# A change to a kernel

A Trainium2 kernel in raw Bass. Each change is traced through the code before it is run; then its result is given, and at the end why.

## The inputs

The reference program's inputs, by name, type and shape:

~~~text
x: float32 [16, 256, 512]
ctx_512: float32 [16, 256, 256]
fside_BxSxS_0: float32 [16, 256, 256]
L0_xattn_a_ln1_g: float32 [512]
L0_xattn_a_ln1_b: float32 [512]
L0_xattn_a_ln2_g: float32 [256]
L0_xattn_a_ln2_b: float32 [256]
L0_xattn_a_Wq: float32 [512, 512]
L0_xattn_a_bq: float32 [512]
L0_xattn_a_Wk: float32 [256, 512]
L0_xattn_a_bk: float32 [512]
L0_xattn_a_Wv: float32 [256, 512]
L0_xattn_a_bv: float32 [512]
L0_xattn_a_Wo: float32 [512, 512]
L0_xattn_a_bo: float32 [512]
L0_xattn_v_ln1_g: float32 [512]
L0_xattn_v_ln1_b: float32 [512]
L0_xattn_v_ln2_g: float32 [256]
L0_xattn_v_ln2_b: float32 [256]
L0_xattn_v_Wq: float32 [512, 512]
L0_xattn_v_bq: float32 [512]
L0_xattn_v_Wk: float32 [256, 512]
L0_xattn_v_bk: float32 [512]
L0_xattn_v_Wv: float32 [256, 512]
L0_xattn_v_bv: float32 [512]
L0_xattn_v_Wo: float32 [512, 512]
L0_xattn_v_bo: float32 [512]
L0_xattn_ln_g: float32 [512]
L0_xattn_ln_b: float32 [512]
L0_xattn_fc_W: float32 [512, 512]
L0_xattn_fc_b: float32 [512]
~~~

## The kernel

This version passes the check below. Parts that the changes do not touch are left out, as marked.

~~~python
from contextlib import ExitStack
import concourse.bass as bass
from concourse import mybir
F32 = mybir.dt.float32
F32R = mybir.dt.float32r
ALU = mybir.AluOpType
ACT = mybir.ActivationFunctionType
AX_X = mybir.AxisListType.X
P = 128
EPS = 1e-5
MODS = ("a", "v")
VECTORS = [((m, n), f"L0_xattn_{MODS[m]}_{n}") for m in (0, 1) for n in ("ln1_g", "ln2_g", "ln2_b", "bq", "bk", "bv")]
VECTORS += [(n, f"L0_xattn_{n}") for n in ("ln_g", "ln_b")]
def build(nc, a):
    B, S, D = a["x"].shape
    D2 = a["ctx_512"].shape[2]
    E = a["L0_xattn_a_Wq"].shape[1]
    DC, EC, D2C = D // P, E // P, D2 // P
    T = S // P
    TILES = 2 * T
    PAIRS = B // 2
    ROWS = TILES * P
    SCALE = float(E) ** -0.5
# ... lines 24 to 28 left out
    def par(m, name):
        return a[f"L0_xattn_{MODS[m]}_{name}"]
    ctx = ExitStack()
    with ctx:
        def sb(name, shape, dt=F32, stack=ctx):
            return stack.enter_context(nc.sbuf_tensor(name, shape, dt))
        def sem(name):
            return ctx.enter_context(nc.semaphore(name))
        prod = [ctx.enter_context(nc.psum_tensor(f"prod{k}", [P, 512], F32)) for k in range(4)]
        turn = [ctx.enter_context(nc.psum_tensor(f"turn{k}", [P, 512], F32)) for k in range(4)]
# ... lines 39 to 50 left out
        u_col = sb("u_col", [P, 2, D2C])
        w_row = sb("w_row", [P, 2, D])
        r0 = sb("r0", [P, TILES, 2])
        r0_scratch = sb("r0_scratch", [P, 2, D2C + EC])
        one_128th = sb("one_128th", [P, 1])
        minus_half = sb("minus_half", [P, TILES])
# ... lines 57 to 78 left out
        z1 = sb("z1", [P, TILES, D])
        z2 = sb("z2", [P, 2, TILES, D2])
        probs = sb("probs", [P, 2, 2, T, S])
        y = sb("y", [P, TILES, D])
        yn = sb("yn", [P, 2, D])
        first = ExitStack()
        WqT = [sb(f"WqT{m}", [P, EC, D], stack=first) for m in (0, 1)]
        w_diag = sb("w_diag", [P, 2, DC, P], stack=first)
        vec_rows = sb("vec_rows", [64, P], stack=first)
        w_scratch = sb("w_scratch", [P, D2 + 1], stack=first)
        norm_rows = sb("norm_rows", [P, 2, 2 * D + 2 * D2 + 1], stack=first)
        M_scaled = sb("M_scaled", [P, 2, DC, D2], stack=first)
        WkT = [sb(f"WkT{m}", [P, EC, D2 + 1], stack=first) for m in (0, 1)]
        first.close()
        z2r_hi = sb("z2r_hi", [P, 2, TILES, D2], F32R)
        z2r_lo = sb("z2r_lo", [P, 2, TILES, D2], F32R)
        z1T_hi = sb("z1T_hi", [P, DC, ROWS], F32R)
        z1T_lo = sb("z1T_lo", [P, DC, ROWS], F32R)
        z2T_hi = sb("z2T_hi", [P, 2, D2C, ROWS], F32R)
        z2T_lo = sb("z2T_lo", [P, 2, D2C, ROWS], F32R)
        tT_hi = sb("tT_hi", [P, 2, D2C, ROWS], F32R)
        tT_lo = sb("tT_lo", [P, 2, D2C, ROWS], F32R)
        second = ExitStack()
        bo_v = sb("bo_v", [P, D], stack=second)
        b2_rows = sb("b2_rows", [P, 2, D2], stack=second)
        scratch = sb("scratch", [P, D2], stack=second)
        fcW_b = sb("fcW_b", [P, DC, D], stack=second)
        Wo = [sb(f"Wo{m}", [P, EC, D], stack=second) for m in (0, 1)]
        second.close()
        WvT = [x_res[:, 2 * m:2 * m + 2, :].rearrange("p n d -> p (n d)").rearrange("p (c e) -> p c e", c=EC)
               for m in (0, 1)]
        fcW = y
        WA_scaled_sb = yn
        WqT_b1 = probs[:].rearrange("p b m t s -> p (b m t s)").rearrange("p (c e) -> p c e", c=EC)
        cT_hi = sb("cT_hi", [P, 2, 2, D2C, S], F32R)
        cT_lo = sb("cT_lo", [P, 2, 2, D2C, S], F32R)
        share_hi = sb("share_hi", [P, 4, 512], F32R)
        share_lo = sb("share_lo", [P, 4, 512], F32R)
        vec_at, NVEC = {}, 0
        for key, name in VECTORS:
            vec_at[key] = (NVEC, a[name].shape[0] // P)
            NVEC += vec_at[key][1]
        def vec_cols(key):
            at, c = vec_at[key]
            return vec[:, at:at + c]
        def col(kind, m, k0=0, k1=4):
            at = (kind * 2 + m) * 4
            return cols[:, at + k0:at + k1]
        r0_cols = cols[:, 32:34]
        u_b2 = cols[:, 34:36]
        G1S, BQ, W, BV = range(4)
        b1_row, g1_row = [[norm_rows[:, m, k * D:(k + 1) * D] for m in (0, 1)] for k in (0, 1)]
        g2_row = [norm_rows[:, m, 2 * D:2 * D + D2] for m in (0, 1)]
        b2_one_row = [norm_rows[:, m, 2 * D + D2:2 * D + 2 * D2 + 1] for m in (0, 1)]
        ld = {k: sem(k + "_loaded") for k in ("vec", "WqT1", "WkT0", "WkT1", "WvT0", "WvT1", "Wo0", "Wo1", "b2_rows", "fc_b",
                                              "fcW", "norm_rows0", "norm_rows1", "rows")}
# ... lines 135 to 141 left out
        g1s_ready = sem("g1s_ready")
        products = sem("products")
        sums = sem("sums")
        bq_cols = sem("bq_cols")
        w_dots = sem("w_dots")
        diag_ready = sem("diag_ready")
        r0_parts = sem("r0_parts")
        r0_full = sem("r0_full")
        r0_ready = sem("r0_ready")
# ... lines 151 to 156 left out
        M_full = sem("M_full")
# ... lines 158 to 161 left out
        u_full = sem("u_full")
        u_ready = sem("u_ready")
# ... lines 164 to 187 left out
        zx_full, zx_hi, zx_lo = sem("zx_full"), sem("zx_hi"), sem("zx_lo")
# ... lines 189 to 214 left out
        def wait(eng, s, pair, per, n):
            v = pair * per + n
            if not isinstance(v, int) or v > 0:
                eng.wait_ge(s, v)
        def passes(hi_l, lo_l, hi_r, lo_r):
            return ((hi_l, hi_r), (hi_l, lo_r), (lo_l, hi_r))
        def steps(program):
            def run(eng):
                program(-1, False, True, True)
                program(0, True, True, True)
                with eng.Fori(1, PAIRS - 2) as i:
                    program(i, True, True, True)
                program(PAIRS - 2, True, True, False)
                program(PAIRS - 1, True, False, False)
            return run
        block = ctx.enter_context(nc.Block())
        @block.sync
        def _(sp):
            def load_x(p):
                for b in (0, 1):
                    sp.dma_start(x_in[:, b * T:(b + 1) * T, :].rearrange("p t d -> p (t d)"),
                                 x_rows[p, :, b, :]).then_inc(x_loaded, 16)
            def load_ctx(p, m):
                sp.dma_start(z2[:, m, :, :].rearrange("p (b t) d -> p b (t d)", b=2),
                             ctx_rows[m][p, :, :, :]).then_inc(ctx_loaded[m], 16)
            def load_res(p):
                for b in (0, 1):
                    sp.dma_start(x_res[:, b * T:(b + 1) * T, :].rearrange("p t d -> p (t d)"),
                                 x_rows[p, :, b, :]).then_inc(res_loaded, 16)
            def weight(dst, src, s):
                sp.dma_start(dst[:], src.rearrange("(c p) n -> p c n", p=P)).then_inc(s, 16)
            def row(dst, src, s):
                sp.dma_start(dst, src[None, :].to_broadcast([P, src.shape[0]])).then_inc(s, 16)
            sp.dma_start(vec_rows[0:NVEC, :], a["vectors"]).then_inc(ld["vec"], 16)
            weight(WkT[0], a["WkT0"], ld["WkT0"])
# ... lines 250 to 272 left out
            def body(i, back, front, norms):
                X, Y, Z = i, i + 1, i + 2
# ... lines 275 to 308 left out
        def _(pe):
            def mm(out, l, r, start, stop):
                return nc.tensor.matmul(out, l, r, start=start, stop=stop)
# ... lines 312 to 314 left out
            for m in (0, 1):
                pe.wait_ge(ld[f"WkT{m}"], 16)
                for j in range(DC):
                    k = m * DC + j
                    if j % 2 == 0 and j // 2 < len(ld[f"WqT{m}"]):
                        pe.wait_ge(ld[f"WqT{m}"][j // 2], 16)
                    if k >= 4:
                        pe.wait_ge(M_scaled_done, k - 3)
                        pe.wait_ge(w_dots, k - 3)
                    for e in range(EC):
                        last = mm(prod[k % 4][:, 0:D2 + 1], WqT[m][:, e, j * P:(j + 1) * P], WkT[m][:, e, :],
                                  e == 0, e == EC - 1)
                    last.then_inc(M_full, 1)
            pe.wait_ge(vec_ready, 1)
            pe.wait_ge(ones_ready, 1)
            def key_term(m):
                pe.wait_ge(M_scaled_done, DC + 3 + m)
                pe.wait_ge(w_dots, DC + 3 + m)
                pe.wait_ge(bq_cols, m + 1)
                for j in range(D2C):
                    for e in range(EC):
                        last = mm(prod[2 + m][:, j:j + 1], WkT[m][:, e, j * P:(j + 1) * P], col(BQ, m, e, e + 1),
                                  e == 0, e == EC - 1)
                last.then_inc(u_full, 1)
            for m in (0, 1):
                pe.wait_ge(diag_ready, m + 1)
# ... lines 341 to 343 left out
                if m == 0:
                    key_term(0)
            def row_terms():
                pe.wait_ge(r0_parts, 6)
                mm(prod[3][:, D2C:D2C + 2], ones[:], r0_cols, True, True).then_inc(r0_full, 1)
            def output_weights():
                for m in (0, 1):
                    pe.wait_ge(ld[f"WvT{m}"], 16)
                    pe.wait_ge(ld[f"Wo{m}"], 16)
                    for j in range(D2C):
                        k = m * D2C + j
                        wait(pe, zc_lo, 0, 4, k + 1)
                        for e in range(EC):
                            last = mm(turn[k][:], WvT[m][:, e, j * P:(j + 1) * P], Wo[m][:, e, :], e == 0, e == EC - 1)
                        last.then_inc(WA_full, 1)
            def constant_rows():
                wait(pe, exp_done, 0, 8, 2)
                pe.wait_ge(row_sums, 2 * EC)
                mm(prod[0][:], ones[:], c_row[:], True, True).then_inc(rows_full, 1)
                wait(pe, exp_done, 0, 8, 4)
                pe.wait_ge(f_parts, 2)
                mm(prod[1][:], ones[:], f_row[:], True, False)
                mm(prod[1][:], ones[:], fcW_b[:, 0, :], False, False)
                mm(prod[1][:], ones[:], fcW_b[:, 1, :], False, True).then_inc(rows_full, 1)
            def body(i, back, front, norms):
                X, Y = i, i + 1
                def turn_z1(k):
                    if k == 0 and back:
                        wait(pe, z1_ready, Y, 4, 4)
                    if not back and k >= 2:
                        pe.wait_ge(w_ready, k - 1)
                    wait(pe, pt_lo, X, 4, k + 1)
                    for n in range(TILES):
                        if k == 0 and not back:
                            pe.wait_ge(z1_ready, n + 1)
                        last = nc.tensor.transpose(turn[k][:, n * P:(n + 1) * P], z1[:, n, k * P:(k + 1) * P], ident[:])
                    last.then_inc(zx_full, 1)
                def context(k):
                    b, m = divmod(k, 2)
                    wait(pe, pt_lo, X, 4, k + 1)
                    wait(pe, out_ready, X - 1, 4, k + 1)
                    if isinstance(i, int) and i == 0 and k < 2:
                        pe.wait_ge(rows_ready, k + 1)
                    if b == 0:
                        wait(pe, z2r_lo_done, X, 2, m + 1)
                    for j in range(D2C):
                        for kt in range(T):
                            l = (z2r_hi[:, m, b * T + kt, j * P:(j + 1) * P], z2r_lo[:, m, b * T + kt, j * P:(j + 1) * P])
                            r = (share_hi[:, k, kt * S:(kt + 1) * S], share_lo[:, k, kt * S:(kt + 1) * S])
                            for q, (ll, rr) in enumerate(passes(*l, *r)):
                                last = mm(prod[k][:, j * S:(j + 1) * S], ll, rr, kt == 0 and q == 0,
                                          kt == T - 1 and q == 2)
                    last.then_inc(c_full, 1)
                def project(k):
                    m, j = divmod(k, D2C)
                    if back:
                        wait(pe, c_lo, X, 4, k + 1)
                    elif k < 2:
                        pe.wait_ge(M_lo_done[0], DC)
                    else:
                        pe.wait_ge(M_lo_done[1], DC)
                        pe.wait_ge(u_ready, 2)
                        pe.wait_ge(r0_ready, 1)
                    for c in range(DC):
                        if k == 0:
                            wait(pe, zx_lo, Y, 4, c + 1)
                        l = (M_hi[:, m, c, j * P:(j + 1) * P], M_lo[:, m, c, j * P:(j + 1) * P])
                        for q, (ll, rr) in enumerate(passes(*l, z1T_hi[:, c, :], z1T_lo[:, c, :])):
                            last = mm(prod[k][:], ll, rr, c == 0 and q == 0, c == DC - 1 and q == 2)
                    last.then_inc(t_full, 1)
                def turn_z2(k):
                    m, j = divmod(k, D2C)
                    wait(pe, z2_ready, Y, 8, 4 * m + 4)
                    wait(pe, zx_lo, Y, 4, k + 1)
                    for n in range(TILES):
                        last = nc.tensor.transpose(turn[k][:, n * P:(n + 1) * P], z2[:, m, n, j * P:(j + 1) * P], ident[:])
                    last.then_inc(zc_full, 1)
                def output(n):
# ... lines 422 to 428 left out
                    for m in (0, 1):
                        for j in range(D2C):
                            l = (cT_hi[:, b, m, j, t * P:(t + 1) * P], cT_lo[:, b, m, j, t * P:(t + 1) * P])
                            for q, (ll, rr) in enumerate(passes(*l, WA_hi[:, m, j, :], WA_lo[:, m, j, :])):
                                last = mm(prod[n][:], ll, rr, (m, j, q) == (0, 0, 0), (m, j, q) == (1, D2C - 1, 2))
                    last.then_inc(f_full, 1)
                def scores(k):
# ... lines 436 to 450 left out
                def turn_y(n):
                    wait(pe, yn_ready, X, 4, n + 1)
                    if front:
                        wait(pe, zc_lo, Y, 4, n + 1)
                    for c in range(DC):
                        last = nc.tensor.transpose(turn[n][:, c * P:(c + 1) * P], yn[:, n % 2, c * P:(c + 1) * P], ident[:])
                    last.then_inc(yt_full, 1)
                def linear(n):
                    wait(pe, yt_lo, X, 4, n + 1)
                    if front:
                        wait(pe, exp_done, Y, 8, 2 * n + 2)
                    for c in range(DC):
                        l = (share_hi[:, n, c * P:(c + 1) * P], share_lo[:, n, c * P:(c + 1) * P])
                        for q, (ll, rr) in enumerate(passes(*l, fc_hi[:, c, :], fc_lo[:, c, :])):
                            last = mm(prod[n][:], ll, rr, c == 0 and q == 0, c == DC - 1 and q == 2)
                    last.then_inc(h_full, 1)
                def turn_probs(k):
# ... lines 468 to 471 left out
                    else:
                        pe.wait_ge(WA_scaled, k + 1)
                        pe.wait_ge(row_sums, 2 * EC)
                    for kt in range(T):
                        for t in range(T):
                            last = nc.tensor.transpose(turn[k][:, kt * S + t * P:kt * S + (t + 1) * P],
                                                       probs[:, b, m, t, kt * P:(kt + 1) * P], ident[:])
                    last.then_inc(pt_full, 1)
                for k in range(4):
                    if front:
                        turn_z1(k)
                    if back:
                        context(k)
                if not back:
                    key_term(1)
                if front:
                    for k in range(4):
                        project(k)
                        turn_z2(k)
                        if not back and k == 0:
                            row_terms()
                for n in range(4):
                    if back:
                        output(n)
                        if n >= 2:
                            turn_y(n - 2)
                if not front:
                    linear(0)
                for k in range(4):
                    if front:
                        scores(k)
                    if back and k in (1, 2):
                        turn_y(k + 1)
                if not back:
                    output_weights()
                for n in range(4):
# ... lines 508 to 514 left out
                if front:
                    turn_probs(3)
                if not back:
                    constant_rows()
            steps(body)(pe)
        @block.scalar
        def _(act):
            def hi(out, in_, **kw):
                return nc.scalar.activation(out, in_, ACT.Identity if "bias" in kw else ACT.Copy, **kw)
            def hi_M(m, j):
                act.wait_ge(M_scaled_done, m * DC + j + 1)
                hi(M_hi[:, m, j, :], M_scaled[:, m, j, :]).then_inc(M_hi_done, 1)
            def sum_products(m):
                act.wait_ge(products, m + 1)
                for e in range(EC):
                    nc.scalar.activation(WqT_b1[:, e, :], WqT_b1[:, e, :], ACT.Copy,
                                         accum_out=col(BQ, m, e, e + 1)).then_inc(sums, 1)
            def diagonals(m):
                for j in range(DC):
                    act.wait_ge(w_dots, m * DC + j + 1)
                    last = hi(w_diag[:, m, j, :], ident[:], scale=col(W, m, j, j + 1))
                last.then_inc(diag_ready, 1)
            act.wait_ge(ident_ready, 1)
            hi_M(0, 0)
            hi_M(0, 1)
            sum_products(0)
            hi_M(0, 2)
            hi_M(0, 3)
            diagonals(0)
            for j in range(DC):
                hi_M(1, j)
            diagonals(1)
            sum_products(1)
            def hi_fc():
                act.wait_ge(ld["fcW"], 16)
                for c in range(DC):
                    hi(fc_hi[:, c, :], fcW[:, c, :], scale=vec_cols("ln_g")[:, c:c + 1]).then_inc(fc_hi_done, 1)
            def hi_WA():
                for m in (0, 1):
                    for j in range(D2C):
                        k = m * D2C + j
                        act.wait_ge(WA_full, k + 1)
                        if k >= 2:
                            act.wait_ge(WA_lo_done, k - 1)
                        hi(WA_scaled_sb[:, k % 2, :], turn[k][:],
                           scale=vec_cols((m, "ln2_g"))[:, j:j + 1]).then_inc(WA_scaled, 1)
                        act.wait_ge(WA_scaled, k + 1)
                        hi(WA_hi[:, m, j, :], WA_scaled_sb[:, k % 2, :]).then_inc(WA_hi_done, 1)
            def rows_c_f():
                for k, row in enumerate((c_row, f_row)):
                    act.wait_ge(rows_full, k + 1)
                    nc.scalar.activation(row[:], prod[k][:], ACT.Copy).then_inc(rows_ready, 1)
            def body(i, back, front, norms):
                X, Y = i, i + 1
                def sum_product(k):
                    n, m = divmod(k, 2)
                    slot = probs[:, k % 4 // 2, k % 2, :, :].rearrange("p t s -> p (t s)")
                    wait(act, r_product, Y, 8, k + 1)
                    nc.scalar.activation(slot, slot, ACT.Copy, accum_out=r_sum[:, n, m:m + 1]).then_inc(r_summed, 1)
                def hi_y(n):
                    wait(act, yt_full, X, 4, n + 1)
                    hi(share_hi[:, n, :], turn[n][:]).then_inc(yt_hi, 1)
                def exp(k):
                    b, m = divmod(k, 2)
                    wait(act, bias_ready, Y, 4, k + 1)
                    for t in range(T):
                        nc.scalar.activation(probs[:, b, m, t, :], prod[k][:, t * S:(t + 1) * S], ACT.Exp,
                                             bias=exp_bias[:, b, m, t:t + 1],
                                             accum_out=exp_sum[:, b, m, t:t + 1]).then_inc(exp_done, 1)
                def normalise(k):
                    b, m = divmod(k, 2)
                    wait(act, inv_ready, Y, 4, k + 1)
                    for t in range(T):
                        nc.scalar.activation(probs[:, b, m, t, :], probs[:, b, m, t, :], ACT.Copy,
                                             scale=exp_inv[:, b, m, t:t + 1]).then_inc(probs_ready, 1)
                for k in range(4):
                    if front:
                        wait(act, zx_full, Y, 4, k + 1)
                        hi(z1T_hi[:, k, :], turn[k][:]).then_inc(zx_hi, 1)
                    if back:
                        b, m = divmod(k, 2)
                        wait(act, c_full, X, 4, k + 1)
                        hi(cT_hi[:, b, m, :, :].rearrange("p j s -> p (j s)"), prod[k][:]).then_inc(c_hi, 1)
                    if back and front and k >= 2:
                        sum_product(2 * k - 4)
                        sum_product(2 * k - 3)
                if not back:
                    for k in range(4):
                        sum_product(k)
                if front:
                    for k in range(4):
                        m, j = divmod(k, D2C)
                        if j == 0:
                            wait(act, z2_ready, Y, 8, 4 * m + 4)
                            hi(z2r_hi[:, m, :, :].rearrange("p n d -> p (n d)"),
                               z2[:, m, :, :].rearrange("p n d -> p (n d)")).then_inc(z2r_hi_done, 1)
                        wait(act, t_full, Y, 4, k + 1)
                        hi(tT_hi[:, m, j, :], prod[k][:], bias=u_col[:, m, j:j + 1]).then_inc(t_hi, 1)
                        wait(act, zc_full, Y, 4, k + 1)
                        hi(z2T_hi[:, m, j, :], turn[k][:]).then_inc(zc_hi, 1)
                        sum_product(k + 4)
                if back:
                    for n in range(3):
                        hi_y(n)
                if not back:
                    hi_fc()
                if front:
# ... lines 622 to 624 left out
                if front:
# ... lines 626 to 631 left out
                    normalise(3)
                    if not back:
                        hi_WA()
                    for k in range(4):
                        wait(act, pt_full, Y, 4, k + 1)
                        hi(share_hi[:, k, :], turn[k][:]).then_inc(pt_hi, 1)
                    if not back:
                        rows_c_f()
            steps(body)(act)
        @block.vector
        def _(dve):
            def lo(out, in_, h):
                return nc.vector.tensor_tensor(out, in_, h.bitcast(F32), ALU.subtract)
            def lo_scaled(out, in_, s, h):
                return nc.vector.scalar_tensor_tensor(out, in_, s, h.bitcast(F32), ALU.mult, ALU.subtract)
            def x_bn_stats(p):
                wait(dve, x_loaded, p, 32, 32)
                for n in range(TILES):
                    nc.vector.bn_stats(x_bn[:, n, :], x_in[:, n, :]).then_inc(x_bn_done, 1)
            def x_bn_wait(p):
                wait(dve, x_bn_done, p, 4, 4)
            def x_bn_aggr():
                for n in range(TILES):
                    nc.vector.bn_aggr(x_mv[:, n, :], x_bn[:, n, :]).then_inc(x_stats, 1)
            def norm_x(p, n):
                wait(dve, x_rstd_done, p, 1, 1)
                nc.vector.tensor_scalar(z1[:, n, :], x_in[:, n, :], x_mv[:, n, 0:1], x_rstd[:, n:n + 1],
                                        ALU.subtract, ALU.mult).then_inc(z1_ready, 1)
            def ctx_bn_stats(p, m):
                wait(dve, ctx_loaded[m], p, 16, 16)
                for n in range(TILES):
                    nc.vector.bn_stats(ctx_bn[:, m, n, :], z2[:, m, n, :]).then_inc(ctx_bn_done, 1)
            def ctx_bn_wait(p, m):
                wait(dve, ctx_bn_done, p, 8, 4 * m + 4)
            def ctx_bn_aggr(m):
                for n in range(TILES):
                    nc.vector.bn_aggr(ctx_mv[:, m, n, :], ctx_bn[:, m, n, :]).then_inc(ctx_stats, 1)
            def norm_ctx(p, m):
                wait(dve, ctx_rstd_done, p, 2, m + 1)
                for n in range(TILES):
                    nc.vector.tensor_scalar(z2[:, m, n, :], z2[:, m, n, :], ctx_mv[:, m, n, 0:1],
                                            ctx_rstd[:, m, n:n + 1], ALU.subtract, ALU.mult).then_inc(z2_ready, 1)
            nc.vector.memset(ones[:], 1.0).then_inc(ones_ready, 1)
            dve.wait_ge(vec_turned, 1)
            nc.vector.tensor_copy(vec[:, 0:NVEC], turn[3][:, 0:NVEC]).then_inc(vec_ready, 1)
            dve.wait_ge(vec_ready, 1)
            for m in (0, 1):
                nc.vector.tensor_scalar(col(G1S, m), vec_cols((m, "ln1_g")), SCALE, None, ALU.mult).then_inc(g1s_ready, 1)
            dve.wait_ge(g1s_ready, 2)
            def lo_M(j):
                dve.wait_ge(M_hi_done, DC + j + 1)
                lo(M_lo[:, 1, j, :], M_scaled[:, 1, j, :], M_hi[:, 1, j, :]).then_inc(M_lo_done[1], 1)
            for k in range(2 * DC):
                m, j = divmod(k, DC)
                dve.wait_ge(ld[f"norm_rows{m}"], 16)
                dve.wait_ge(M_full, k + 1)
                nc.vector.scalar_tensor_tensor(M_scaled[:, m, j, :], prod[k % 4][:, 0:D2], col(G1S, m, j, j + 1),
                                               g2_row[m], ALU.mult, ALU.mult).then_inc(M_scaled_done, 1)
                if k > 0:
                    dve.wait_ge(w_dots, k)
                nc.vector.tensor_tensor_reduce(w_scratch[:], prod[k % 4][:, 0:D2 + 1], b2_one_row[m], 1.0, 0.0, ALU.mult,
                                               ALU.add, col(W, m, j, j + 1)).then_inc(w_dots, 1)
                if k == 3:
                    x_bn_stats(0)
                    x_bn_wait(0)
                    x_bn_aggr()
            def w_rows(m):
                dve.wait_ge(w_full, m + 1)
                nc.vector.scalar_tensor_tensor(w_row[:, m, :], turn[2 + m][:], SCALE, g1_row[m], ALU.mult,
                                               ALU.mult).then_inc(w_ready, 1)
            w_rows(0)
            for n in range(TILES):
                norm_x(0, n)
            w_rows(1)
            ctx_bn_stats(0, 0)
            ctx_bn_wait(0, 0)
            ctx_bn_aggr(0)
            dve.wait_ge(w_ready, 2)
            def key_terms():
                for m in (0, 1):
                    dve.wait_ge(u_full, m + 1)
                    nc.vector.scalar_tensor_tensor(u_col[:, m, :], prod[2 + m][:, 0:D2C], SCALE, vec_cols((m, "ln2_g")),
                                                   ALU.mult, ALU.mult).then_inc(u_ready, 1)
                    nc.vector.tensor_tensor_reduce(r0_scratch[:, m, 0:D2C], prod[2 + m][:, 0:D2C], vec_cols((m, "ln2_b")),
                                                   1.0, 0.0, ALU.mult, ALU.add, u_b2[:, m:m + 1]).then_inc(r0_parts, 1)
                    nc.vector.tensor_tensor_reduce(r0_scratch[:, m, D2C:D2C + EC], col(BQ, m), vec_cols((m, "bk")),
                                                   1.0, 0.0, ALU.mult, ALU.add, r0_cols[:, m:m + 1]).then_inc(r0_parts, 1)
                dve.wait_ge(r0_parts, 4)
                nc.vector.tensor_tensor(r0_cols, r0_cols, u_b2, ALU.add).then_inc(r0_parts, 2)
            def row_terms():
                dve.wait_ge(r0_full, 1)
                for n in range(TILES):
                    last = nc.vector.tensor_scalar(r0[:, n, :], prod[3][:, D2C:D2C + 2], SCALE, None, ALU.mult)
                last.then_inc(r0_ready, 1)
            def value_bias(k):
                m, half = divmod(k, 2)
                if k == 0:
                    dve.wait_ge(ld["b2_rows"], 32)
                if half == 0:
                    dve.wait_ge(ld[f"WvT{m}"], 16)
                for e in (2 * half, 2 * half + 1):
                    if m + e:
                        dve.wait_ge(dots, m * EC + e)
                    nc.vector.tensor_tensor_reduce(scratch[:], WvT[m][:, e, :], b2_rows[:, m, :], 1.0, 0.0, ALU.mult,
                                                   ALU.add, col(BV, m, e, e + 1)).then_inc(dots, 1)
                if half:
                    dve.wait_ge(dots, (m + 1) * EC)
                    nc.vector.tensor_tensor(col(BV, m), col(BV, m), vec_cols((m, "bv")), ALU.add).then_inc(bv_ready, 1)
            def output_row(k):
                m, half = divmod(k, 2)
                if half == 0:
                    dve.wait_ge(ld[f"Wo{m}"], 16)
                    dve.wait_ge(bv_ready, m + 1)
                for e in (2 * half, 2 * half + 1):
                    if m + e == 0:
                        dve.wait_ge(rows_begun, 3)
                    else:
                        dve.wait_ge(row_sums, m * EC + e)
                    nc.vector.scalar_tensor_tensor(c_row[:], Wo[m][:, e, :], col(BV, m, e, e + 1), c_row[:], ALU.mult,
                                                   ALU.add).then_inc(row_sums, 1)
            def lo_fc(c):
                dve.wait_ge(fc_hi_done, c + 1)
                lo_scaled(fc_lo[:, c, :], fcW[:, c, :], vec_cols("ln_g")[:, c:c + 1], fc_hi[:, c, :]).then_inc(fc_lo_done, 1)
            def body(i, back, front, norms):
                X, Y, Z = i, i + 1, i + 2
                for k in range(4):
                    if front:
                        wait(dve, zx_hi, Y, 4, k + 1)
                        lo(z1T_lo[:, k, :], turn[k][:], z1T_hi[:, k, :]).then_inc(zx_lo, 1)
                    if back:
                        b, m = divmod(k, 2)
                        wait(dve, c_hi, X, 4, k + 1)
                        lo(cT_lo[:, b, m, :, :].rearrange("p j s -> p (j s)"), prod[k][:],
                           cT_hi[:, b, m, :, :].rearrange("p j s -> p (j s)")).then_inc(c_lo, 1)
                if not back:
                    key_terms()
                    norm_ctx(0, 0)
                    ctx_bn_stats(0, 1)
                    ctx_bn_wait(0, 1)
                    ctx_bn_aggr(1)
                    for j in range(DC):
                        lo_M(j)
                    dve.wait_ge(M_lo_done[1], DC)
                    row_terms()
                    norm_ctx(0, 1)
                if norms and back:
                    x_bn_stats(Z)
                if front:
                    for k in range(4):
                        m, j = divmod(k, D2C)
                        wait(dve, t_hi, Y, 4, k + 1)
                        if norms and back and k == 0:
                            x_bn_wait(Z)
                        nc.vector.scalar_tensor_tensor(tT_lo[:, m, j, :], prod[k][:], u_col[:, m, j:j + 1],
                                                       tT_hi[:, m, j, :].bitcast(F32), ALU.add,
                                                       ALU.subtract).then_inc(t_lo, 1)
                        if norms and back and k == 0:
                            x_bn_aggr()
                        wait(dve, zc_hi, Y, 4, k + 1)
                        lo(z2T_lo[:, m, j, :], turn[k][:], z2T_hi[:, m, j, :]).then_inc(zc_lo, 1)
                        if isinstance(i, int) and i == 0:
                            lo_fc(k)
                if isinstance(i, int) and i == 0:
                    dve.wait_ge(fc_lo_done, DC)
                def norm_x_tiles(n0, n1):
                    wait(dve, r_product, Y, 8, 8)
                    for n in range(n0, n1):
                        norm_x(Z, n)
                if norms and back:
                    norm_x_tiles(0, TILES - 2)
                def norm_y(n):
                    wait(dve, y_rstd_done, X, 4, n + 1)
                    if n >= 2:
                        wait(dve, yt_full, X, 4, n - 1)
                    nc.vector.tensor_scalar(yn[:, n % 2, :], y[:, n, :], y_mv[:, n, 0:1], y_rstd[:, n:n + 1],
                                            ALU.subtract, ALU.mult).then_inc(yn_ready, 1)
                def lo_y(n):
                    wait(dve, yt_hi, X, 4, n + 1)
                    lo(share_lo[:, n, :], turn[n][:], share_hi[:, n, :]).then_inc(yt_lo, 1)
                def invert(k):
                    b, m = divmod(k, 2)
                    wait(dve, exp_done, Y, 8, 2 * k + 2)
                    nc.vector.reciprocal(exp_inv[:, b, m, :], exp_sum[:, b, m, :]).then_inc(inv_ready, 1)
                def row_max(k):
                    b, m = divmod(k, 2)
                    wait(dve, s_full, Y, 4, k + 1)
                    nc.vector.tensor_reduce(neg_max[:, b, m, :], prod[k][:].rearrange("p (t s) -> p t s", t=T),
                                            AX_X, ALU.max, negate=True).then_inc(max_ready, 1)
                if back:
                    for n in range(4):
                        wait(dve, f_full, X, 4, n + 1)
                        wait(dve, res_ready, X, 4, n + 1)
                        wait(dve, stored[n // T], X - 1, 16, 16)
                        nc.vector.tensor_tensor(y[:, n, :], prod[n][:], x_res[:, n, :], ALU.add).then_inc(y_ready, 1)
                        if n > 0:
                            norm_y(n - 1)
# ... lines 828 to 872 left out
                for n in range(4):
# ... lines 874 to 878 left out
                    if back:
                        wait(dve, h_full, X, 4, n + 1)
                        wait(dve, yf_ready, X, 4, n + 1)
                        nc.vector.tensor_tensor(y[:, n, :], prod[n][:], y[:, n, :], ALU.add).then_inc(out_ready, 1)
                    if norms:
                        if n >= 2:
# ... lines 885 to 893 left out
            steps(body)(dve)
        @block.gpsimd
        def _(pool):
            nc.gpsimd.memset(ident[:], 0.0).then_inc(zeroed, 1)
            pool.wait_ge(zeroed, 1)
            nc.gpsimd.affine_select(out=ident[:], in_=ident[:], compare_op=ALU.not_equal, fill=1.0, base=0,
                                    pattern=[[-1, P]], channel_multiplier=1).then_inc(ident_ready, 1)
            nc.gpsimd.memset(minus_half[:], -0.5).then_inc(zeroed, 1)
            nc.gpsimd.memset(eps[:], EPS).then_inc(zeroed, 1)
            nc.gpsimd.memset(one_128th[:], 1.0 / P).then_inc(zeroed, 1)
            pool.wait_ge(zeroed, 4)
            def rstd(ve, out, mv, width, stats, stats_at, ve_done, ve_at, done):
                wait(pool, stats, *stats_at)
                nc.gpsimd.tensor_tensor(ve, mv, eps[:, 0:width], ALU.add).then_inc(ve_done, 1)
                wait(pool, ve_done, *ve_at)
                nc.gpsimd.tensor_tensor(out, ve, minus_half[:, 0:width], ALU.pow).then_inc(done, 1)
            def rstd_x(p):
                rstd(x_ve[:], x_rstd[:], x_mv[:, :, 1], TILES, x_stats, (p, 4, 4), x_ve_done, (p, 1, 1), x_rstd_done)
            def rstd_ctx(p, m):
                rstd(ctx_ve[:, m, :], ctx_rstd[:, m, :], ctx_mv[:, m, :, 1], TILES, ctx_stats, (p, 8, 4 * m + 4),
                     ctx_ve_done, (p, 2, m + 1), ctx_rstd_done)
            def product(m):
                pool.wait_ge(ld[f"norm_rows{m}"], 16)
                for loaded in ld[f"WqT{m}"]:
                    pool.wait_ge(loaded, 16)
                if m:
                    pool.wait_ge(sums, EC)
                nc.gpsimd.tensor_tensor(WqT_b1, WqT[m][:], b1_row[m][:, None, :].to_broadcast([P, EC, D]),
                                        ALU.mult).then_inc(products, 1)
            def bq_column(m):
                pool.wait_ge(sums, (m + 1) * EC)
                nc.gpsimd.tensor_tensor(col(BQ, m), col(BQ, m), vec_cols((m, "bq")), ALU.add).then_inc(bq_cols, 1)
            def lo_M(j):
                pool.wait_ge(M_hi_done, j + 1)
                nc.gpsimd.tensor_tensor(M_lo[:, 0, j, :], M_scaled[:, 0, j, :], M_hi[:, 0, j, :].bitcast(F32),
                                        ALU.subtract).then_inc(M_lo_done[0], 1)
            pool.wait_ge(vec_ready, 1)
            product(0)
            for j in range(DC):
                lo_M(j)
            bq_column(0)
            rstd_x(0)
            product(1)
            bq_column(1)
            pool.wait_ge(w_ready, 2)
            def linear_row_products():
                pool.wait_ge(ld["fcW"], 16)
                nc.gpsimd.tensor_tensor(fcW_b[:], fcW[:], vec_cols("ln_b")[:, :, None].to_broadcast([P, DC, D]),
                                        ALU.mult).then_inc(f_parts, 1)
            def linear_row_sum():
                pool.wait_ge(f_parts, 1)
                nc.gpsimd.tensor_tensor(fcW_b[:, 0:2, :], fcW_b[:, 0:2, :], fcW_b[:, 2:4, :], ALU.add).then_inc(f_parts, 1)
            def lo_WA(k):
                m, j = divmod(k, D2C)
                pool.wait_ge(WA_hi_done, k + 1)
                nc.gpsimd.tensor_tensor(WA_lo[:, m, j, :], WA_scaled_sb[:, k % 2, :], WA_hi[:, m, j, :].bitcast(F32),
                                        ALU.subtract).then_inc(WA_lo_done, 1)
            def body(i, back, front, norms):
                X, Y, Z = i, i + 1, i + 2
                if front:
                    wait(pool, z1_ready, Y, 4, 4)
                    for k in range(2 * TILES):
                        n, m = divmod(k, 2)
                        if k < 4:
                            wait(pool, pt_full, X, 4, k + 1)
                        else:
                            wait(pool, r_summed, Y, 8, k - 3)
                        nc.gpsimd.tensor_tensor(probs[:, k % 4 // 2, k % 2, :, :].rearrange("p t s -> p (t s)"),
                                                z1[:, n, :], w_row[:, m, :], ALU.mult).then_inc(r_product, 1)
                        if not back and k in (1, 3):
                            rstd_ctx(0, k // 2)
                if back:
                    wait(pool, res_loaded, X, 32, 32)
                    if isinstance(i, int) and i == 0:
                        pool.wait_ge(rows_ready, 1)
                    for n in range(TILES):
                        nc.gpsimd.tensor_tensor(x_res[:, n, :], x_res[:, n, :], c_row[:], ALU.add).then_inc(res_ready, 1)
                if norms and back:
                    rstd_x(Z)
                if not back:
                    pool.wait_ge(ld["fc_b"], 16)
                    pool.wait_ge(ld["rows"], 32)
                    nc.gpsimd.tensor_tensor(c_row[:], c_row[:], bo_v[:], ALU.add).then_inc(rows_begun, 1)
                    nc.gpsimd.tensor_tensor(f_row[:], f_row[:], one_128th[:].to_broadcast([P, D]),
                                            ALU.mult).then_inc(rows_begun, 1)
                    pool.wait_ge(rows_begun, 2)
                    nc.gpsimd.tensor_tensor(c_row[:], c_row[:], one_128th[:].to_broadcast([P, D]),
                                            ALU.mult).then_inc(rows_begun, 1)
                def lo_z2_rows():
                    for m in (0, 1):
                        wait(pool, z2r_hi_done, Y, 2, m + 1)
                        nc.gpsimd.tensor_tensor(z2r_lo[:, m, :, :].rearrange("p n d -> p (n d)"),
                                                z2[:, m, :, :].rearrange("p n d -> p (n d)"),
                                                z2r_hi[:, m, :, :].rearrange("p n d -> p (n d)").bitcast(F32),
                                                ALU.subtract).then_inc(z2r_lo_done, 1)
# ... lines 989 to 994 left out
                if front:
                    wait(pool, r_summed, Y, 8, 8)
                    if not back:
                        pool.wait_ge(r0_ready, 1)
                    nc.gpsimd.tensor_tensor(r_sb[:], r_sum[:], r0[:], ALU.add).then_inc(r_ready, 1)
                    wait(pool, r_ready, Y, 1, 1)
                    for k in range(4):
                        b, m = divmod(k, 2)
                        wait(pool, max_ready, Y, 4, k + 1)
                        r = r_sb[:, b * T:(b + 1) * T, m]
                        nc.gpsimd.tensor_tensor(neg_top[:, b, m, :], neg_max[:, b, m, :], r, ALU.subtract).then_inc(top_ready, 1)
                        wait(pool, top_ready, Y, 4, k + 1)
                        nc.gpsimd.tensor_tensor(exp_bias[:, b, m, :], neg_top[:, b, m, :], r, ALU.add).then_inc(bias_ready, 1)
                if back:
                    if isinstance(i, int) and i == 0:
                        pool.wait_ge(rows_ready, 2)
                    for n in range(TILES):
                        wait(pool, yn_ready, X, 4, n + 1)
                        nc.gpsimd.tensor_tensor(y[:, n, :], y[:, n, :], f_row[:], ALU.add).then_inc(yf_ready, 1)
                if not back:
                    lo_z2_rows()
# ... lines 1016 to 1026 left out
def kernel(**inputs):
# ... lines 1028 to 1042 left out
    for name, value in laid.items():
        v = _np.ascontiguousarray(value)
        arrays[f"in_{name}_dram"] = v
        aps[name] = nc.dram_tensor(f"in_{name}_dram", v.shape, _mybir.dt.from_np(v.dtype), kind="ExternalInput").ap()
    aps["out"] = nc.dram_tensor("out_0_dram", inputs["x"].shape, _mybir.dt.float32, kind="ExternalOutput").ap()
# ... lines 1048 to 1051 left out
~~~

## The check

Each version is built for the chip and then run in the instruction-level simulator with its race detector on. The run must end, and the outputs must be finite and agree with the reference within bounds. A version can fail by a data race, a semaphore race, a deadlock, NaN or inf, wrong values, a read of memory that it has not written, or a refusal by the build. The simulator fills memory that was never written with NaN and refuses most reads of bytes that still belong to an earlier tile.

## Change 1, to the kernel above

~~~diff
--- before.py
+++ after.py
@@ -109,7 +109,7 @@
                for m in (0, 1)]
         fcW = y
         WA_scaled_sb = yn
-        WqT_b1 = probs[:].rearrange("p b m t s -> p (b m t s)").rearrange("p (c e) -> p c e", c=EC)
+        WqT_b1 = [probs[:].rearrange("p b m t s -> p (b m t s)").rearrange("p (c e) -> p c e", c=EC), WqT[1]]
         cT_hi = sb("cT_hi", [P, 2, 2, D2C, S], F32R)
         cT_lo = sb("cT_lo", [P, 2, 2, D2C, S], F32R)
         share_hi = sb("share_hi", [P, 4, 512], F32R)
@@ -402,8 +402,9 @@
                         pe.wait_ge(M_lo_done[0], DC)
                     else:
                         pe.wait_ge(M_lo_done[1], DC)
-                        pe.wait_ge(u_ready, 2)
-                        pe.wait_ge(r0_ready, 1)
+                        pe.wait_ge(u_ready, k - 1)
+                        if k == 3:
+                            pe.wait_ge(r0_ready, 1)
                     for c in range(DC):
                         if k == 0:
                             wait(pe, zx_lo, Y, 4, c + 1)
@@ -482,13 +483,13 @@
                         turn_z1(k)
                     if back:
                         context(k)
-                if not back:
-                    key_term(1)
                 if front:
                     for k in range(4):
                         project(k)
                         turn_z2(k)
                         if not back and k == 0:
+                            key_term(1)
+                        if not back and k == 1:
                             row_terms()
                 for n in range(4):
                     if back:
@@ -527,7 +528,7 @@
             def sum_products(m):
                 act.wait_ge(products, m + 1)
                 for e in range(EC):
-                    nc.scalar.activation(WqT_b1[:, e, :], WqT_b1[:, e, :], ACT.Copy,
+                    nc.scalar.activation(WqT_b1[m][:, e, :], WqT_b1[m][:, e, :], ACT.Copy,
                                          accum_out=col(BQ, m, e, e + 1)).then_inc(sums, 1)
             def diagonals(m):
                 for j in range(DC):
@@ -544,7 +545,6 @@
             for j in range(DC):
                 hi_M(1, j)
             diagonals(1)
-            sum_products(1)
             def hi_fc():
                 act.wait_ge(ld["fcW"], 16)
                 for c in range(DC):
@@ -599,6 +599,7 @@
                         sum_product(2 * k - 4)
                         sum_product(2 * k - 3)
                 if not back:
+                    sum_products(1)
                     for k in range(4):
                         sum_product(k)
                 if front:
@@ -707,15 +708,15 @@
             ctx_bn_wait(0, 0)
             ctx_bn_aggr(0)
             dve.wait_ge(w_ready, 2)
-            def key_terms():
-                for m in (0, 1):
-                    dve.wait_ge(u_full, m + 1)
-                    nc.vector.scalar_tensor_tensor(u_col[:, m, :], prod[2 + m][:, 0:D2C], SCALE, vec_cols((m, "ln2_g")),
-                                                   ALU.mult, ALU.mult).then_inc(u_ready, 1)
-                    nc.vector.tensor_tensor_reduce(r0_scratch[:, m, 0:D2C], prod[2 + m][:, 0:D2C], vec_cols((m, "ln2_b")),
-                                                   1.0, 0.0, ALU.mult, ALU.add, u_b2[:, m:m + 1]).then_inc(r0_parts, 1)
-                    nc.vector.tensor_tensor_reduce(r0_scratch[:, m, D2C:D2C + EC], col(BQ, m), vec_cols((m, "bk")),
-                                                   1.0, 0.0, ALU.mult, ALU.add, r0_cols[:, m:m + 1]).then_inc(r0_parts, 1)
+            def key_term(m):
+                dve.wait_ge(u_full, m + 1)
+                nc.vector.scalar_tensor_tensor(u_col[:, m, :], prod[2 + m][:, 0:D2C], SCALE, vec_cols((m, "ln2_g")),
+                                               ALU.mult, ALU.mult).then_inc(u_ready, 1)
+                nc.vector.tensor_tensor_reduce(r0_scratch[:, m, 0:D2C], prod[2 + m][:, 0:D2C], vec_cols((m, "ln2_b")),
+                                               1.0, 0.0, ALU.mult, ALU.add, u_b2[:, m:m + 1]).then_inc(r0_parts, 1)
+                nc.vector.tensor_tensor_reduce(r0_scratch[:, m, D2C:D2C + EC], col(BQ, m), vec_cols((m, "bk")),
+                                               1.0, 0.0, ALU.mult, ALU.add, r0_cols[:, m:m + 1]).then_inc(r0_parts, 1)
+            def row_parts():
                 dve.wait_ge(r0_parts, 4)
                 nc.vector.tensor_tensor(r0_cols, r0_cols, u_b2, ALU.add).then_inc(r0_parts, 2)
             def row_terms():
@@ -764,7 +765,7 @@
                         lo(cT_lo[:, b, m, :, :].rearrange("p j s -> p (j s)"), prod[k][:],
                            cT_hi[:, b, m, :, :].rearrange("p j s -> p (j s)")).then_inc(c_lo, 1)
                 if not back:
-                    key_terms()
+                    key_term(0)
                     norm_ctx(0, 0)
                     ctx_bn_stats(0, 1)
                     ctx_bn_wait(0, 1)
@@ -772,8 +773,9 @@
                     for j in range(DC):
                         lo_M(j)
                     dve.wait_ge(M_lo_done[1], DC)
-                    row_terms()
                     norm_ctx(0, 1)
+                    key_term(1)
+                    row_parts()
                 if norms and back:
                     x_bn_stats(Z)
                 if front:
@@ -791,6 +793,8 @@
                         lo(z2T_lo[:, m, j, :], turn[k][:], z2T_hi[:, m, j, :]).then_inc(zc_lo, 1)
                         if isinstance(i, int) and i == 0:
                             lo_fc(k)
+                        if not back and k == 1:
+                            row_terms()
                 if isinstance(i, int) and i == 0:
                     dve.wait_ge(fc_lo_done, DC)
                 def norm_x_tiles(n0, n1):
@@ -917,8 +921,8 @@
                 for loaded in ld[f"WqT{m}"]:
                     pool.wait_ge(loaded, 16)
                 if m:
-                    pool.wait_ge(sums, EC)
-                nc.gpsimd.tensor_tensor(WqT_b1, WqT[m][:], b1_row[m][:, None, :].to_broadcast([P, EC, D]),
+                    pool.wait_ge(M_full, 2 * DC)
+                nc.gpsimd.tensor_tensor(WqT_b1[m][:], WqT[m][:], b1_row[m][:, None, :].to_broadcast([P, EC, D]),
                                         ALU.mult).then_inc(products, 1)
             def bq_column(m):
                 pool.wait_ge(sums, (m + 1) * EC)
@@ -934,7 +938,6 @@
             bq_column(0)
             rstd_x(0)
             product(1)
-            bq_column(1)
             pool.wait_ge(w_ready, 2)
             def linear_row_products():
                 pool.wait_ge(ld["fcW"], 16)
@@ -962,6 +965,8 @@
                                                 z1[:, n, :], w_row[:, m, :], ALU.mult).then_inc(r_product, 1)
                         if not back and k in (1, 3):
                             rstd_ctx(0, k // 2)
+                        if not back and k == 1:
+                            bq_column(1)
                 if back:
                     wait(pool, res_loaded, X, 32, 32)
                     if isinstance(i, int) and i == 0:
~~~

### Trace

1. The hunks in order.
 - `WqT_b1` becomes a list: the `probs` view for m=0, `WqT[1]` itself for m=1.
 - `project(k)`, k=2,3: `u_ready` at k-1; `r0_ready` only at k=3.
 - PE: `key_term(1)` moves from before `project(0)` to after `turn_z2(0)`. `row_terms` moves from k=0 to k=1. Banks prod[2], prod[3].
 - ACT: `sum_products` indexes `WqT_b1[m]`. `sum_products(1)` moves from before the body to after the four `z1T_hi` copies.
 - DVE: `key_terms` is split into `key_term(m)` and `row_parts`; `row_terms` moves into the k loop.
 - Pool: `product(1)` waits `M_full` 8 instead of `sums` 4. `bq_column(1)` moves after product k=1 of the body.

2. Shapes. `turn[k][:, c*P:...]` with DC=4 gives D=512, and `col` has four entries, so EC=4. `D2C*S` fills 512 columns with four `project` calls, so D2C=2, D2=256, S=256, T=2, TILES=4, ROWS=512. Check: `probs` has 2·2·2·256 = 2048 elements per partition, equal to EC·D, so the m=0 view still fits.

3. Which memory is shared? `first.close()` precedes `z2r_hi`, so the buffers allocated next take the addresses of the `first` stack. Bytes from that base:
 - First stack: WqT0 0–8192, WqT1 8192–16384, w_diag –20480, vec_rows –20992, w_scratch –22020, norm_rows (2·1537·4 = 12296) –34316, M_scaled –42508, WkT0 –46620, WkT1 –50732.
 - Later: z2r_hi 0–8192, z2r_lo –16384, z1T_hi –24576, z1T_lo –32768, z2T_hi –40960, z2T_lo –49152, tT_hi –57344.
 Alignment padding would shift these by tens of bytes only.

4. In-place product over `WqT[1]`. Does PE still read it? The M matmuls with m=1 are its PE readers; `pe` increments `M_full` once per j, so 8 = 2·DC means all have finished. `pool.wait_ge(M_full, 2 * DC)` closes that. The alias z2r_lo is written by `lo_z2_rows` in the prologue only after the `bias_ready` work, which follows `r_summed` 8, after ACT's `sum_products(1)`. Closed.

5. `sum_products(0)` and the `probs` slots: Pool's `bq_column(0)` waits `sums` 4 before the body writes `probs`. Closed.

6. Deadlock around `bq_column(1)`. Pool does body products k=0,1, then waits `sums` 8. ACT reaches `sum_products(1)` after `zx_full` 1..4, which need `z1_ready` and `w_ready`, both from DVE before its body. `products` 2 was posted by Pool before the body. ACT does not need Pool products k≥2 until after `sum_products(1)`. No cycle.

7. Deadlock around `key_term(1)`. PE needs `project(0)` (M_lo_done[0] 4, zx_lo 4), `turn_z2(0)` (z2_ready 4) and bq_cols 2. DVE posts zx_lo and runs `norm_ctx(0,0)` before it waits `u_full` 2. `row_terms` on PE needs r0_parts 6, posted by `row_parts` before DVE's k loop. `project(3)` needs r0_ready, posted after DVE k=1, which needs only zc_full 2. No cycle.

8. `u_col[:,1]` with `project(2)` waiting only `u_ready` 1. PE already passed `r0_parts` 6 in `row_terms`, and that comes from an instruction on DVE after both `u_col` writes and the reads of prod[2] and prod[3]. The Trainium skill's tensor-engine page calls the VectorE queue strict FIFO; here the explicit `r0_parts` 4 wait also covers the reductions. Nothing fails here. `prod[3]` at `project(3)` is covered by `r0_ready`.

9. Now the moved reader of `WkT[1]`. `key_term(1)` executes `mm(prod[2 + m][:, j:j + 1], WkT[m][:, e, j * P:(j + 1) * P], ...)`. WkT1 occupies 46620–50732; tT_hi begins at 49152, and `tT_hi[:, 0, 0, :]` covers 49152–51200. They share 1580 bytes: WkT1 from its byte 2532, within e=2, and all of e=3. Who writes them, and when? ACT: `wait(act, t_full, Y, 4, k + 1)` with k=0, Y=0 is `t_full` 1, then `hi(tT_hi[:, m, j, :], prod[k][:], bias=...)`. `t_full` 1 is posted by `project(0)`, which PE now issues before `key_term(1)`. Is there another wait holding ACT? Only `z2_ready` 4, from `norm_ctx(0, 0)`, which DVE runs before `key_term(1)`. None of these follows the `WkT[1]` reads. In the earlier order `key_term(1)` preceded `project(0)` on PE, whose matmuls complete in program order, so `t_full` covered it. That cover is gone.

10. Could `key_term(1)` itself be late enough to matter? It also waits `bq_cols` 2 and follows four transposes, so ACT's copy commonly lands first and corrupts the keys' weights. Either way an SBUF write and a read of the same bytes are unordered.

11. A second effect of moving `sum_products(1)`. Its `act.wait_ge(products, m + 1)` used to keep ACT from starting `z1T_hi` until `product(1)` finished. `product(1)` reads `b1_row[1]` = norm_rows 22020+6148 = 28168–30216, inside z1T_lo, offset 3592–5640: chunks c=1 and c=2. DVE writes `z1T_lo[:, 1, :]` after `zx_hi` 2, from ACT after `zx_full` 2. PE's `turn_z1(1)` needs `z1_ready`, nothing from Pool's `product(1)`. So DVE may overwrite `b1_row[1]` while Pool still reads it: a second unordered pair.

12. M_scaled (34316–42508) overlaps z2T_hi and z2T_lo, whose prologue writes come after `zc_full`; `lo_M` on Pool and DVE finish before `project(0)` and the DVE loop respectively. For z2T_hi[0,0], 32768–34816, the first M_scaled bytes (m=0, j=0) were read before `M_lo_done[0]` 4, which `project(0)` waits for. Closed.

13. Weighing. No cycle and no illegal operand was found. Two races exist on every schedule in the sense that no wait orders the pair: `z1T_lo` against `norm_rows`, met earlier, and `tT_hi[0,0]` against `WkT[1]`. Wrong values could also result, but the race detector should report the unordered access first. The forecast is a data race in SBUF.

Verdict before the run: it fails with a data race (chance of passing: 4 in 100).

### Result

The version failed with a data race.

~~~text
RaceCondition: Single-core race (core 0)
WRITE(z1T_lo) without proper synchronization with prior op READ(norm_rows) which is Pool instruction #19, but this WRITE is only synchronized with Pool instructions through #18.
Prior Instruction I-3243 :  PL TensorTensor wait:S[M_full]>=8 out=[dt.float32@WqT1_set:[[2048, 128], [1, 2048]]] in=[dt.float32@WqT1_set:[[2048, 128], [1, 2048]], dt.float32@norm_rows_set+1537:[[3074, 128], [0, 4], [1, 512]]] op=AluOpType.mult  update:S[products]++1
Current Instruction I-2430 : DVE TensorTensor wait:S[zx_hi]>=2 out=[dt.float32r@z1T_lo_set+512:[[2048, 128], [1, 512]]] in=[dt.float32@turn1_set:[[512, 128], [1, 512]], dt.float32@z1T_hi_set+512:[[2048, 128], [1, 512]]] op=AluOpType.subtract  update:S[zx_lo]++1
~~~

## Trying a fix

Steps 11 and 9. Step 11 is the message: DVE's write of `z1T_lo` chunk 1 (offset 512) is ordered through Pool #18, while `product(1)`, #19, reads `norm_rows` from 1537. Step 9's `tT_hi`/`WkT[1]` pair remains hidden. Here each later writer can wait for the reader's own count.

~~~diff
--- before.py
+++ after.py
@@ -610,4 +610,6 @@
                             hi(z2r_hi[:, m, :, :].rearrange("p n d -> p (n d)"),
                                z2[:, m, :, :].rearrange("p n d -> p (n d)")).then_inc(z2r_hi_done, 1)
+                        if not back and k == 0:
+                            act.wait_ge(u_full, 2)
                         wait(act, t_full, Y, 4, k + 1)
                         hi(tT_hi[:, m, j, :], prod[k][:], bias=u_col[:, m, j:j + 1]).then_inc(t_hi, 1)
@@ -759,4 +761,6 @@
                     if front:
                         wait(dve, zx_hi, Y, 4, k + 1)
+                        if not back and k == 1:
+                            dve.wait_ge(products, 2)
                         lo(z1T_lo[:, k, :], turn[k][:], z1T_hi[:, k, :]).then_inc(zx_lo, 1)
                     if back:
~~~

`products` 2 puts `product(1)` before DVE's chunks 1 to 3; `u_full` 2 puts `key_term(1)` before `tT_hi[:, 0, 0, :]`. Both counts are final, so no later increment can race. Pool reaches `product(1)` without DVE's body, and PE's `key_term(1)` needs only `z2_ready`, `zx_lo` and `bq_cols`, all posted without ACT's `tT_hi`, so no cycle appears. `u_col[:, 1]` stays ordered through `r0_parts` 6. The remaining risk is another overlap or a wait in left-out lines. Chance of passing: 88 in 100.

The patched version passed the check.

The pass confirms that neither race is reported with both waits; no run tested either hunk alone, and the patched version was not run on a chip. Both waits cure by supplying order: ACT's first `tT_hi` copy gives up its overlap with `key_term(1)`. ACT could instead wait `products` 2 before `z1T_hi[:, 1, :]`. The forecast's "needs only" is false: `key_term(1)` also waits `M_scaled_done` and `w_dots`, which DVE posts before its body, and `project(0)`, ahead of it on PE, waits `M_lo_done[0]`, which Pool posts before its body.

## Why change 1 failed

In the passing kernel ACT ran `sum_products(1)`, with `act.wait_ge(products, m + 1)`, before any `z1T_hi` copy, so DVE's later wait on ACT also implied a finished `product(1)`. The Trainium skill's architecture page gives the rule: engines run in parallel and synchronise only through semaphores. A chip could overwrite the bias row in mid-read and give a wrong BQ column (not run).

The trace in hindsight. Step 11 decided it: it names both accesses, the lost `products` wait and chunk c=1, and its bytes recount.

Step 9 is false in "Only `z2_ready` 4": before that copy ACT also runs `sum_product(0)` to `sum_product(3)`, waiting `r_product` up to 4, and Pool posts 3 and 4 after issuing `bq_column(1)`. Nothing there waits for the `WkT[1]` reads, so that pair was unordered by the code, over 1572 of the 1580 bytes that step 9 counts: `key_term(1)` does not read the last column of each `WkT[1]` row. No message names it; the patched version orders it by `u_full` 2.

Step 7's "needs only zc_full 2" is false too: DVE's k=1 also waits `t_hi` 2, ACT runs `sum_product(4)` with `r_product` 5 before its second copies, and `row_terms` on DVE waits `r0_full` 1. None of these needs `project(3)`, so the step's "No cycle" holds.

Step 10's "commonly lands first" is a guess that the waits named for step 9 weaken.

To carry over. When a wait or a read moves later on one engine, list the accesses of other engines that its old place ordered indirectly, above all where a closed allocation stack lets later tensors reuse the addresses, and recheck each overlapping byte range.
